# A change to a kernel

A Trainium2 kernel in raw Bass. Each change is traced through the code before it is run; then its result is given, and at the end why.

## The inputs

From the reference program:

~~~python
kernel_name = 'mk_seq_preln_d1_jaxref_r8_c625b3'
~~~

The reference program's inputs, by name, type and shape:

~~~text
L0_attn_x: float32 [4, 1024, 256]
L0_attn_Wqa: float32 [256, 64]
L0_attn_Wqb: float32 [64, 3072]
L0_attn_Wkva: float32 [256, 128]
L0_attn_Wkvb: float32 [64, 4096]
L0_attn_Wout: float32 [2048, 256]
L0_ffn_gate_w: float32 [64, 256]
L0_ffn_mask_up_w: float32 [8, 256, 8]
L0_ffn_gate_proj_w: float32 [8, 176, 256]
L0_ffn_up_proj_w: float32 [8, 176, 256]
L0_ffn_down_proj_w: float32 [8, 256, 176]
L0_ffn_inv_map: int32 [8, 8]
~~~

## The kernel

This version passes the check below. Parts that the changes do not touch are left out, as marked.

~~~python
import numpy as np
import concourse.bass as bass
from concourse import mybir
from contextlib import ExitStack
F32 = mybir.dt.float32
F32R = mybir.dt.float32r
BF16 = mybir.dt.bfloat16
I32 = mybir.dt.int32
ALU = mybir.AluOpType
ACT = mybir.ActivationFunctionType
AX = mybir.AxisListType
B, N, D = 4, 1024, 256
H, NOPE, VD, ROPE = 16, 128, 128, 64
QH = NOPE + ROPE
RANK = 64
P = 128
KC = D // P
NT = N // P
PAIRS = H // 2
# ... lines 20 to 23 left out
GI = G * I
MC = GI // P
GU = 2 * I
GB = 2 * P
QC = 512
NC2 = N // QC
PW = [[(4 * c + j + 1) * P for j in range(4)] for c in range(NC2)]
# ... lines 31 to 34 left out
PARTS = [4, 8]
RING = 5
OB = 4
WQ = 2 * P
def mm(nc, out, lhsT, rhs, start, stop):
    return nc.tensor.matmul(out, lhsT, rhs, start=start, stop=stop, skip_group_check=True)
# ... lines 41 to 49 left out
def attention_prepare(nc, t, ins, block):
    with ExitStack() as ctx:
        def sb(name, shape, dt=F32):
            return ctx.enter_context(nc.sbuf_tensor(name, shape, dt))
        def sem(name):
            return t.sem(name)
# ... lines 56 to 61 left out
        xTh, xTl = sb("xTh", [P, 2, KC, N], F32R), sb("xTl", [P, 2, KC, N], F32R)
        u_rot1, u_rot2 = sb("u_rot1", [P, 2, QC]), sb("u_rot2", [64, 2, QC])
        wqt = sb("wq_turned", [P, 2, 2, ROPE], F32R)
        stats, aggr = sb("stats", [P, B, NT, 6]), sb("aggr", [P, 2, NT, 2])
# ... lines 66 to 145 left out
        HEADS = list(range(4, H)) + [0, 1, 2, 3]
# ... lines 147 to 170 left out
        COUNT = {}
# ... lines 172 to 178 left out
        def before(b, n=1):
# ... lines 180 to 203 left out
        t.last_of = {x[0]: done(x) for order in (TENSOR, VECTOR, SCALAR, POOL) for x in order}
# ... lines 205 to 281 left out
        def _(pe):
# ... lines 283 to 324 left out
            def products(x):
                i = x[1]
                w = heads[:, i, :]
                pe.wait_ge(heads_loaded[i // 4], 32)
                mm(nc, ps[:, bank(x), 0:RANK], w[:, 0:P], w[:, P:P + RANK], True, True)
                return mm(nc, ps[:, bank(x), RANK:RANK + D], w[:, P + RANK:], wout[:, HEADS[i], :], True, True)
            job = {"xT_ps": transpose_x, "proj_ps": project, "values_ps": transpose_values, "prod_ps": products}
# ... lines 332 to 337 left out
        def _(act):
# ... lines 339 to 373 left out
            def products_high(x):
                i = x[1]
                h, at = HEADS[i], bank(PR(i))
# ... lines 377 to 398 left out
            job = {"turned_high": turned_high, "u_high": early_high, "in_high": in_high, "x_normal": normalize, "xT_high": input_high, "xq_high": query_input,
# ... lines 400 to 404 left out
        def _(dve):
# ... lines 406 to 408 left out
            def statistics(x):
                _, b, g = x
                dve.wait_ge(x_loaded[b % 2][g], 16 * (turn(b) // 2 + 1))
                for i in range(4):
                    nc.vector.bn_stats(stats[:, b, 4 * g + i, :], xb[b % 2][:, 4 * g + i, :]).then_inc(bn_done, 1)
# ... lines 414 to 422 left out
            def query_low(x):
                _, b, c = x
                cols = slice(c * QC, (c + 1) * QC)
# ... lines 426 to 445 left out
            def products_low(x):
                i = x[1]
                h, at = HEADS[i], bank(PR(i))
# ... lines 449 to 479 left out
            job = {"turned_low": turned_low, "u_rotated": early_rotated, "u_turned": early_turned,
# ... lines 481 to 483 left out
            for x in VECTOR:
                job[x[0]](x).then_inc(DONE[x[0]], 1)
        @block.gpsimd
        def _(pool):
            def scale(x):
                _, b, g = x
                n, at = COUNT[x], (slice(None), b % 2, slice(4 * g, 4 * g + 4))
                pool.wait_ge(*done(ST(b, g)))
                nc.gpsimd.tensor_scalar(vareps[at], aggr[at][:, :, 1], EPS, None, ALU.add).then_inc(epsilon, 1)
                nc.gpsimd.tensor_scalar(nmean[at], aggr[at][:, :, 0], -1.0, None, ALU.mult)
                pool.wait_ge(epsilon, n)
                nc.gpsimd.tensor_tensor(rstd[at], vareps[at], minus_half[:], ALU.pow).then_inc(root, 1)
# ... lines 496 to 502 left out
            def key_low(x):
                _, b, c = x
                cols = slice(c * QC, (c + 1) * QC)
# ... lines 506 to 513 left out
            job = {"u_added": early_sum, "u_low": lambda x: early_low(nc.gpsimd, x), "scale_ready": scale, "k_added": key_sum, "k_low": key_low}
            nc.gpsimd.memset(minus_half[:], -0.5)
            nc.gpsimd.memset(t.mask[:, 0:N - P], 0.0).then_inc(t.mask_cleared, 1)
            for x in POOL:
                job[x[0]](x).then_inc(DONE[x[0]], 1)
HT, HN = NT // 2, N // 2
WORDS = [5 * KC * GB, 6 * KC * GB]
PIECES = [[(a, min(a + (1024 if a < 2048 else 512), w)) for a in (0, 1024, 2048, 2560) if a < w] for w in WORDS]
FIRST_QUAD, SECOND_QUAD = (0, 2, 1), (1, 0, 2, 3)
# ... lines 523 to 531 left out
def router_state(t, ins, sb, sem):
# ... lines 533 to 538 left out
    t.stats, t.aggr, t.rstd = sb("f_stats", [P, HT, 6]), sb("f_aggr", [P, HT, 2]), sb("f_rstd", [P, HT])
# ... lines 540 to 548 left out
    t.xTh, t.xTl, t.sT = t.qh, t.ql, t.xq
# ... lines 550 to 554 left out
    t.xn_ready, t.xT_ps, t.xT_h, t.xT_l = sem("f_xn_ready"), sem("f_xT_ps"), sem("f_xT_h"), sem("f_xT_l")
    t.lg_ps, t.lg_sub, t.lg_exp, t.w_sel = sem("logits_ps"), sem("logits_shifted"), sem("logits_exp"), sem("w_selected")
    t.wT_ps, t.wT_sb = sem("wselT_ps"), sem("wselT_sb")
    t.fl_ps, t.fl_sub, t.fl_exp = sem("flat_ps"), sem("flat_shifted"), sem("flat_exp")
    t.soft_rdy, t.sT_ps, t.sT_rdy = sem("soft_ready"), sem("sT_ps"), sem("sT_ready")
    t.first_high, t.first_low = sem("first_quad_high"), sem("first_quad_low")
    t.mu_loaded, t.x2_stored = sem("mask_up_loaded"), sem("x2_stored")
    t.mw_ps, t.mw_h, t.mw_rdy = sem("mw_ps"), sem("mw_high"), sem("mw_ready")
    t.mw_zero, t.mw_l, t.mass_turned, t.mass_kept = sem("mw_zero"), sem("mw_low"), sem("mass_turned"), sem("mass_kept")
# ... lines 564 to 566 left out
def early_experts(nc, t):
    with ExitStack() as ctx:
        def sb(name, shape, dt=F32):
            return ctx.enter_context(nc.sbuf_tensor(name, shape, dt))
        t.wth, t.wtl = [], []
        t.x2.append(sb("x2_1", [P, HT, D]))
        t.mu4 = sb("mu4", [P, KC, G, 4 * GS])
        for q in range(2):
            t.wth.append(sb(f"wth_{q}", [P, WORDS[q]], F32R))
            t.wtl.append(sb(f"wtl_{q}", [P, WORDS[q]], F32R))
        t.x2.append(sb("x2_2", [P, HT, D]))
        t.mwh, t.mw = sb("mwh", [P, 2, MASK_WORDS], F32R), sb("mw", [P, 2, MASK_WORDS], F32R)
    t.raw[0].append(t.raw_third)
    t.raw[1].append(t.v32[:, 1].rearrange("p t c -> p (t c)"))
def half_cols(H):
    return slice(H % 2 * HN, (H % 2 + 1) * HN)
def load_experts(nc, t, ins, q, pieces):
    for (a, b), raw in list(zip(PIECES[q], t.raw[q]))[pieces]:
        nc.sync.dma_start(raw, ins["gate_up"][:, q * WORDS[0] + a:q * WORDS[0] + b]).then_inc(t.gu_loaded[q], 16)
# ... lines 586 to 591 stand in the diff
    return w[q][:, first:first + GB].rearrange("p (u c) -> p u c", u=2)[:, :, rows]
def mask_windows(q):
    pure = [(4 * q + gg, 6 * q + gg, 0, P, 0) for gg in range(4)]
    mixed = {}
    for m, at in [(10, GB)] + [(5, GB + 96)] if q else [(4, GB)]:
        for gg in range(4):
            mixed[m, gg] = (4 * q + gg, m, 0, 48, at)
        for g, rows, _ in MEMBERS[m]:
            mixed[m, g % 4] = (g, m, min(rows.start, P - 48), 48, at)
# ... lines 601 to 606 left out
        for g, m, first, width, at in mask_windows(q):
# ... lines 608 to 614 left out
def mask_low(nc, t, q, bank):
    nc.vector.wait_ge(t.mw_h, q + 1)
    nc.vector.scalar_tensor_tensor(out=t.mw[:, q, mask_words(q)], in0=bank[:, mask_words(q)], scalar=t.hl_sign[:, 1:2],
                                   in1=t.mwh[:, q, mask_words(q)].bitcast(F32), op0=ALU.mult, op1=ALU.add)        .then_inc(t.mw_l, 1)
# ... lines 619 to 621 left out
def mask_spread(nc, t, q):
    nc.gpsimd.wait_ge(t.mw_l, q + 1)
    nc.gpsimd.wait_ge(t.mw_zero, 2 * q + 2)
    copied = MASK_DONE[4] if q else 0
    for m in (5, 6, 7, 8, 9, 10) if q else range(5):
        for g, rows, _ in MEMBERS[m]:
            row = slice(32 * (g % 4), 32 * (g % 4) + 32)
            if m in MIXED:
                at = GB + 96 if m == 5 else GB
                first = rows.start - min(rows.start, P - 48)
# ... lines 632 to 642 left out
    to = t.mass_dram[H % 2].rearrange("g (t a i) -> a (g t) i", a=4, i=32)
    for a in range(4):
        nc.sync.dma_start(to[a], t.massT[32 * a:32 * a + 32, :]).then_inc(t.mass_kept, 16)
def first_quad_high(nc, t, n):
    (a, b), raw = PIECES[0][n], t.raw[0][n]
    nc.scalar.wait_ge(t.gu_loaded[0], 16 * len(PIECES[0]))
    nc.scalar.copy(t.wth[0][:, a:b], raw).then_inc(t.first_high, 1)
def first_quad_low(nc, t, n):
    (a, b), raw = PIECES[0][n], t.raw[0][n]
    nc.vector.wait_ge(t.first_high, FIRST_QUAD.index(n) + 1)
    nc.vector.tensor_tensor(t.wtl[0][:, a:b], raw, t.wth[0][:, a:b].bitcast(F32), ALU.subtract).then_inc(t.first_low, 1)
def load_router(nc, t, ins):
    nc.sync.dma_start(t.x2[0][:], t.x2_dram.rearrange("b (t p) d -> b p t d", p=P)[0][:, 0:HT, :])\
        .then_inc(t.x2_loaded[0], 16)
    nc.sync.dma_start(t.gw_raw[:], ins["gate_w"]).then_inc(t.r_loaded, 16)
    nc.sync.dma_start(t.hl_sign[:], ins["hl_sign"]).then_inc(t.r_loaded, 16)
    nc.sync.dma_start(t.eid[:], ins["eid"]).then_inc(t.r_loaded, 16)
    nc.sync.dma_start(t.inv_raw[:], ins["inv_map"].partition_broadcast(P)).then_inc(t.r_loaded, 16)
# ... lines 661 to 666 left out
def router_tensor(nc, t, H, part, bank):
    pe = nc.tensor
    if part in (0, 1):
        k, xn = part, t.xn_others if H else t.xn_first
        if k == 0:
            pe.wait_ge(t.xn_ready, HT * (H + 1))
            if H >= 1:
                pe.wait_ge(t.sT_rdy, 2 * H)
        elif H >= 1:
            pe.wait_ge(t.xT_l, 2 * H + 1)
        for i in range(HT):
            last = pe.transpose(bank[:, i * P:(i + 1) * P], xn[:, i, k * P:(k + 1) * P], t.ident[:])
        last.then_inc(t.xT_ps, 1)
    elif part == 2:
        pe.wait_ge(t.xT_l, 2 * H + 2)
        if H == 0:
            pe.wait_ge(t.gw_l, 1)
        for i in range(HT):
            tok = slice(H % 2 * HN + i * P, H % 2 * HN + (i + 1) * P)
            for k in range(KC):
                mm(nc, bank[:, 2 * i * E:2 * (i + 1) * E], t.xTh[:, k, tok],
                   t.gw[:, k].rearrange("p a e -> p (a e)"), k == 0, False)
                last = mm(nc, bank[:, 2 * i * E:(2 * i + 1) * E], t.xTl[:, k, tok], t.gw[:, k, 0], False, k == KC - 1)
        last.then_inc(t.lg_ps, 1)
    elif part == 3:
        pe.wait_ge(t.w_sel, H + 1)
        for i in range(HT // 2):
            last = pe.transpose(bank[:, i * P:(i + 1) * P], t.wsel[:, 2 * i:2 * i + 2, :].rearrange("p t e -> p (t e)"),
                                t.ident[:])
        last.then_inc(t.wT_ps, 1)
    elif part == 4:
        pe.wait_ge(t.wT_sb, H + 1)
        for i in range(HT):
            last = mm(nc, bank[:, i * E:(i + 1) * E], t.wselT[:, i // 2, :], t.onehot[:, i % 2, :], True, True)
        last.then_inc(t.fl_ps, 1)
    else:
        q = part - 5
        if q == 0:
            pe.wait_ge(t.soft_rdy, 4 * H + 4)
        else:
            pe.wait_ge(t.sT_rdy, 2 * H + 1)
        for i in range(HT):
            src = t.sst[:, i * G + 4 * q:i * G + 4 * q + 4, :].rearrange("p g s -> p (g s)")
            last = pe.transpose(bank[:, i * P:(i + 1) * P], src, t.ident[:])
        last.then_inc(t.sT_ps, 1)
def router_scalar(nc, t, H, part, bank):
    act = nc.scalar
    if part in (0, 1):
        act.wait_ge(t.xT_ps, 2 * H + part + 1)
        act.copy(t.xTh[:, part, half_cols(H)], bank).then_inc(t.xT_h, 1)
# ... lines 717 to 722 left out
    elif part == 4:
        act.wait_ge(t.fl_sub, H + 1)
# ... lines 725 to 728 left out
def router_vector(nc, t, H, part, bank):
# ... lines 730 to 738 left out
    if part == 0:
        dve.wait_ge(t.x2_loaded[H % 3], 16 * (H // 3 + 1))
        for i in range(HT):
            dve.bn_stats(t.stats[:, i, :], t.x2[H % 3][:, i, :]).then_inc(t.st1, 1)
# ... lines 743 to 745 left out
        for i in range(HT):
            dve.bn_aggr(t.aggr[:, i, :], t.stats[:, i, :]).then_inc(t.st2, 1)
    elif part in (1, 2):
        k = part - 1
        dve.wait_ge(t.xT_h, 2 * H + k + 1)
        dve.tensor_tensor(t.xTl[:, k, half_cols(H)], bank, t.xTh[:, k, half_cols(H)].bitcast(F32),
                          ALU.subtract).then_inc(t.xT_l, 1)
# ... lines 753 to 773 left out
    elif part == 6:
# ... lines 775 to 785 left out
        dve.tensor_tensor(lgf, lgf, t.r8[:].unsqueeze(2).to_broadcast([P, HT * G, GS]), ALU.subtract)\
            .then_inc(t.fl_sub, 1)
# ... lines 788 to 820 left out
    to = t.xn_others if H else t.xn_first
    nc.gpsimd.tensor_scalar(to[:, i, :], t.x2[H % 3][:, i, :], t.aggr[:, i, 0:1], t.rstd[:, i:i + 1], ALU.subtract,
                            ALU.mult).then_inc(t.xn_ready, 1)
def attention(nc, t, ins, block):
    with ExitStack() as ctx:
        def sb(name, shape, dt=F32):
            return ctx.enter_context(nc.sbuf_tensor(name, shape, dt))
        def sem(name):
            return t.sem(name)
        qh, ql, rot1, mask = t.qh, t.ql, t.rot1, t.mask
        pT = [sb("pT_first", [P, 2, BLOCKS[0], 4 * S32]), None]
        probs = sb("probs", [P, RING, N])
        pT[1] = sb("pT_second", [P, 2, BLOCKS[1], 4 * S32])
        acc = sb("acc", [P, 2, NT, D])
        o32 = sb("o32", [P, NC2, QC])
        oh, ol = sb("oh", [P, N], F32R), sb("ol", [P, N], F32R)
        rot2 = sb("rot2", [64, 2, QC])
        vrep = sb("vrep", [P, 2, N // S32, RANK])
# ... lines 839 to 845 stand in the diff
        keys_loaded = [sem("keys_even_loaded"), sem("keys_odd_loaded")]
        values_loaded = [sem("values_even_loaded"), sem("values_odd_loaded")]
        acc_loaded = [sem("x_even_loaded"), sem("x_odd_loaded")]
        x2_stored, mask_loaded, mask_cleared = t.x2_stored, t.mask_loaded, t.mask_cleared
# ... lines 850 to 857 left out
        pv_done = sem("pv_done")
        o_sb, o_high, o_low = sem("o_in_sbuf"), sem("o_high"), sem("o_low")
        y_ps, y_added = sem("y_ps"), sem("y_added")
# ... lines 861 to 866 left out
        def PV(c, part):
            return ("p", c, part)
        def Y(c, i):
            return ("y", c, i)
# ... lines 871 to 892 left out
        def O(c):
            return ("o", c)
        def OHIGH(c):
            return ("ohigh", c)
        def OLOW(c):
            return ("olow", c)
        def ACC(c, i):
            return ("acc", c, i)
# ... lines 901 to 940 left out
        AFTER_EXPERTS = [x for x in VECTOR if x[0] == "max" and x[1] == 1][2]
        def R(part):
            return ("router", part)
        LAST = B * PAIRS
# ... lines 945 to 958 stand in the diff
            if x[0] in ("q", "raw", "sw", "rot", "high", "low"):
                return 1 if x[1] == 0 else 0
            if x[0] in ("s", "max", "exp", "tr"):
                return 0
            if x[0] in ("y", "acc"):
# ... lines 964 to 978 left out
        def scalar_body(r):
            return body(SCALAR, SCALAR_FIRST, SCALAR_LAST, r)
        def pool_body(r):
            return [] if r < 0 else body(POOL, POOL_FIRST, POOL_LAST, r)
        def sync_body(r):
            return body(SYNC, SYNC_FIRST, SYNC_LAST, r)
        SS = [x for x in TENSOR if x[0] == "s"]
        COUNT, KINDS = {}, {}
# ... lines 987 to 993 stand in the diff
            return COUNT[x, r]
        def of(kind, x):
            return (kind,) + x[1:]
        def at_pair(x, pair):
            return count(x, pair - age(x))
        def last_of(kind, c, pair):
            return max(at_pair(x, pair) for x in TENSOR + VECTOR + SCALAR if x[0] == kind and x[1] == c)
# ... lines 1001 to 1005 left out
        def rot_slot(x, r):
            return (count(of("raw", x), r) - 1) % 2
        def bank_of(x, r):
            return (BANK_LAST if r == LAST else BANK_FIRST if r == 0 else BANK)[x]
        def banks_of(x, r):
            if x[0] == "p":
# ... lines 1012 to 1018 stand in the diff
            users = set()
            for bank in banks_of(x, r):
                n = USERS[bank].index((x, r))
# ... lines 1022 to 1027 left out
        def rotate(eng, x, r):
            _, c, a = x
            n, k = count(x, r), rot_slot(x, r)
            cols = slice(c * QC, (c + 1) * QC)
            eng.wait_ge(q_swapped[k], 32 * ((count(of("raw", x), r) + 1) // 2))
            eng.tensor_tensor(rot2[:, k, :], rot2[:, k, :], t.sinT[:, cols], ALU.mult).then_inc(q_turned, 1)
            eng.tensor_tensor(rot1[0:64, k, :], rot1[0:64, k, :], t.cosT[0:64, cols], ALU.mult).then_inc(q_turned, 1)
            eng.wait_ge(q_turned, 2 * n)
            eng.tensor_tensor(rot1[0:64, k, :], rot1[0:64, k, :], rot2[:, k, :], ALU.add).then_inc(q_add, 1)
        def query_low(eng, x, r):
            _, c, a = x
            cols = slice(c * QC, (c + 1) * QC)
            eng.wait_ge(q_high, count(HIGH(c, a), r))
# ... lines 1041 to 1046 left out
        def _(sp):
            def keep_inverses(x, r):
                c, pair = x[1], r + age(x)
                if pair > 0:
                    sp.wait_ge(o_sb, at_pair(O(c), pair - 1))
                sp.wait_ge(l_turned, count(INV(c), r))
# ... lines 1053 to 1060 left out
            def swap(x, r):
                k = rot_slot(x, r)
                sp.wait_ge(q_raw, count(of("raw", x), r))
                sp.dma_start(rot2[0:32, k, :], rot1[32:64, k, :]).then_inc(q_swapped[k], 16)
                sp.dma_start(rot2[32:64, k, :], rot1[0:32, k, :]).then_inc(q_swapped[k], 16)
            def load_wq(pair):
                sp.dma_start(t.wqs[:, pair % 2].bitcast(F32), t.wq_dram[pair % PAIRS]).then_inc(wq_loaded[pair % 2], 16)
            def queries_of_second_half(pair):
                sp.wait_ge(q_ps, max(at_pair(Q(1, a), pair) for a in range(2)))
            def scores_of(pair):
                sp.wait_ge(s_ready, max(last_of("s", c, pair) for c in range(NC2)))
            def load_keys(b, n, half):
                keys, cols = (t.kTh, t.kTl, t.xq)[n], slice(half * QC, (half + 1) * QC)
# ... lines 1074 to 1078 left out
            def load_acc(b, n):
                tiles = slice(2 * n, 2 * n + 2)
                sp.dma_start(acc[:, 1 - b % 2, tiles, :], x_v[b][:, tiles, :]).then_inc(acc_loaded[b % 2], 16)
            def store_acc(b, n):
                tiles = slice(2 * n, 2 * n + 2)
                sp.dma_start(x2_v[b][:, tiles, :], acc[:, 1 - b % 2, tiles, :]).then_inc(x2_stored, 16)
            def all_added(pair):
                for c in range(NC2):
                    sp.wait_ge(y_added, last_of("acc", c, pair))
            def after_job(r, n):
                b, k = divmod(r, PAIRS)
                if r == 0:
                    if n == 1:
# ... lines 1092 to 1094 left out
                        for k in range(2):
                            sp.dma_start(t.wq_dram[k], t.wqs[:, k].bitcast(F32)).then_inc(wq_kept[k], 16)
# ... lines 1097 to 1112 left out
                if b in (1, 2) and n == 5 and 3 <= k <= 6:
                    sp.wait_ge(x2_stored, 64 * b)
                    load_acc(b + 1, k - 3)
                if r == LAST - PAIRS:
                    if n == 1:
                        sp.wait_ge(x2_stored, 64)
# ... lines 1119 to 1123 left out
            job = {"spw": keep_inverses, "spr": spread_inverses, "sw": swap}
            for kind in ("proj_ps", "u_low", "x_normal", "scale_ready", "prod_low", "rope_low"):
                sp.wait_ge(*t.last_of[kind])
            for r in BODIES:
                if 1 <= r and r + 1 < LAST:
# ... lines 1129 to 1131 left out
                    if r == 1:
                        sp.wait_ge(t.wq_stored, 16 * (PAIRS - 2))
# ... lines 1134 to 1140 left out
                if r in (PAIRS + 1, 2 * PAIRS + 1):
                    sp.wait_ge(pv_done, last_of("p", 1, r - 2))
# ... lines 1143 to 1145 left out
                if r == LAST - 1:
                    queries_of_second_half(LAST - 2)
                    load_experts(nc, t, ins, 0, slice(2, 3))
                    sp.wait_ge(pv_done, last_of("p", 0, LAST - 1))
                    sp.dma_start(t.x2[1][:], x2_v[0][:, HT:2 * HT, :]).then_inc(t.x2_loaded[1], 16)
                    sp.dma_start(t.mu4[:], ins["mask_up_w"]).then_inc(t.mu_loaded, 16)
            scores_of(LAST - 1)
            queries_of_second_half(LAST - 1)
            load_experts(nc, t, ins, 1, slice(0, 4))
# ... lines 1155 to 1163 stand in the diff
                def banks_free(x):
                    for bank in banks_of(x, r):
                        if USERS[bank][0] == (x, r):
                            for reader in t.bank_free[bank]:
                                pe.wait_ge(*reader)
                    for y, rr in bank_users(x, r):
                        if y[0] == "s":
                            pe.wait_ge(e_done, count(of("exp", y), rr))
                        elif y[0] == "q":
                            pe.wait_ge(q_raw, count(of("raw", y), rr))
                        elif y[0] == "p":
                            pe.wait_ge(o_sb, count(O(y[1]), rr))
                        elif y[0] == "y":
                            pe.wait_ge(y_added, count(of("acc", y), rr))
# ... lines 1178 to 1184 left out
                def q_job(x):
# ... lines 1186 to 1190 left out
                    else:
                        pe.wait_ge(*t.last_of["prod_low"])
# ... lines 1193 to 1197 left out
                def s_job(x):
# ... lines 1199 to 1203 left out
                    else:
                        pe.wait_ge(q_split, at_pair(LOW(c, a), r))
                    banks_free(x)
                    w, off = PW[c][j], place(c, j)
                    at = at_of(x, r)
                    tok = slice((4 * c + j) * P, (4 * c + j + 1) * P)
# ... lines 1210 to 1217 left out
                def pv_job(x):
                    _, c, part = x
                    pair = r + age(x)
                    if part == 0:
# ... lines 1222 to 1224 left out
                        pe.wait_ge(p_turned, last_of("tr", c, pair))
# ... lines 1226 to 1238 left out
                    last.then_inc(pv_done, 1)
                def y_job(x):
                    _, c, i = x
                    pair = r + age(x)
                    pe.wait_ge(o_low, at_pair(OLOW(c), pair))
                    banks_free(x)
                    for k in range(2):
                        tok = slice((4 * c + 2 * i + k) * P, (4 * c + 2 * i + k + 1) * P)
                        out = banks[:, bank_of(x, r), k * D:(k + 1) * D]
                        for n, (o, w) in enumerate(((oh, t.w2h), (oh, t.w2l), (ol, t.w2h))):
                            last = mm(nc, out, o[:, tok], w[:, pair % PAIRS, :], n == 0, n == 2)
                    last.then_inc(y_ps, 1)
                def router_job(x):
                    part = x[1]
                    if part in (0, 1):
                        banks_free(x)
# ... lines 1255 to 1263 stand in the diff
                run(r)
        @block.scalar
        def _(act):
            def run(r):
                def raw_job(x):
                    _, c, a = x
                    act.wait_ge(q_ps, count(Q(c, a), r))
                    n = count(x, r)
                    if n > 2:
                        y, rr = next(z for z in RAWS if count(*z) == n - 2)
                        act.wait_ge(q_split, count(of("low", y), rr))
                    nc.scalar.copy(rot1[:, rot_slot(x, r), :], banks[:, bank_of(Q(c, a), r), :]).then_inc(q_raw, 1)
                def high_job(x):
                    _, c, a = x
                    pair = r + age(x)
                    act.wait_ge(q_add, count(ROT(c, a), r))
                    if pair > 0:
                        act.wait_ge(s_ready, max(at_pair(y, pair - 1) for y in SS if y[1:3] == (c, a)))
                    nc.scalar.copy(qh[:, a, c * QC:(c + 1) * QC], rot1[:, rot_slot(x, r), :]).then_inc(q_high, 1)
                def exp_job(x):
                    _, c, a, j = x
                    w, at = PW[c][j], at_of(S(c, a, j), r)
                    if r > 0:
                        act.wait_ge(l_inv, at_pair(INV(c), r - 1))
                    before = slot_before(x, r)
                    if before:
                        act.wait_ge(p_turned, count(of("tr", before[0]), before[1]))
                    act.wait_ge(m_ready, count(MAX(c, a, j), r))
# ... lines 1292 to 1294 left out
                def ohigh_job(x):
                    _, c = x
                    pair = r + age(x)
                    act.wait_ge(o_sb, count(O(c), r))
                    if pair > 0:
                        act.wait_ge(y_ps, max(at_pair(Y(c, i), pair - 1) for i in range(2)))
                    nc.scalar.copy(oh[:, c * QC:(c + 1) * QC], o32[:, c, :]).then_inc(o_high, 1)
                def router_job(x):
                    router_scalar(nc, t, 0, x[1], router_bank(x[1]))
                def mask_job(x):
                    mask_high(nc, t, 0, banks[:, BANK_LAST[MASK], :])
                def quad_job(x):
                    act.wait_ge(p_turned, last_of("tr", 1, LAST - 1))
                    act.wait_ge(pv_done, last_of("p", 0, LAST - 1))
                    first_quad_high(nc, t, x[1])
                job = {"raw": raw_job, "high": high_job, "exp": exp_job, "ohigh": ohigh_job, "router": router_job,
# ... lines 1311 to 1317 left out
            act.wait_ge(*t.last_of["prod_ps"])
# ... lines 1319 to 1322 left out
        def _(dve):
            def run(r):
                def max_job(x):
                    _, c, a, j = x
                    at = at_of(S(c, a, j), r)
# ... lines 1328 to 1330 left out
                    dve.wait_ge(s_ready, count(S(c, a, j), r))
# ... lines 1332 to 1335 left out
                def turn_job(x):
                    _, c, a, j = x
                    w = PW[c][j]
                    dve.wait_ge(e_done, count(EXP(c, a, j), r))
                    if r > 0:
                        dve.wait_ge(pv_done, last_of("p", c, r - 1))
                    if r == 0 and c == 1:
                        dve.wait_ge(t.wq_stored, 16 * (PAIRS - 2))
                        for kind in ("proj_ps", "rope_high", "turned_high", "in_high", "k_low", "k_high"):
                            dve.wait_ge(*t.last_of[kind])
# ... lines 1346 to 1348 left out
                def inv_job(x):
                    _, c = x
                    pair = r + age(x)
                    dve.wait_ge(e_done, last_of("exp", c, pair))
# ... lines 1353 to 1356 left out
                    dve.wait_ge(l_inv, count(x, r))
                    nc.vector.transpose(linv_t[:, c, :], linv[:, c, :]).then_inc(l_turned, 1)
                def o_job(x):
                    _, c = x
                    pair = r + age(x)
                    dve.wait_ge(pv_done, last_of("p", c, pair))
                    dve.wait_ge(l_sb[c], 32 * (pair + 1))
                    if pair > 0:
                        dve.wait_ge(o_low, at_pair(OLOW(c), pair - 1))
                    nc.vector.tensor_tensor(by_token(o32[:, c, :]),
                                            banks[:, OB:OB + 4, 0:4 * S32].rearrange("p a (j i) -> p a j i", j=4),
                                            by_token(linv_b[:, c, :]), ALU.mult).then_inc(o_sb, 1)
                def acc_job(x):
# ... lines 1370 to 1375 left out
                    dve.wait_ge(y_ps, count(Y(c, i), r))
                    nc.vector.tensor_tensor(to, banks[:, bank_of(Y(c, i), r), :], to, ALU.add).then_inc(y_added, 1)
# ... lines 1378 to 1382 left out
                def router_job(x):
                    part = x[1]
                    if part == 1:
                        dve.wait_ge(s_ready, max(last_of("s", c, LAST - 1) for c in range(NC2)))
                        dve.wait_ge(m_ready, max(last_of("max", c, LAST - 1) for c in range(NC2)))
# ... lines 1388 to 1391 left out
                def mask_job(x):
# ... lines 1393 to 1395 left out
                job = {"max": max_job, "tr": turn_job, "inv": inv_job, "o": o_job, "acc": acc_job,
# ... lines 1397 to 1408 left out
        def _(pool):
            def run(r):
# ... lines 1411 to 1414 left out
                def olow_job(x):
                    _, c = x
                    cols = slice(c * QC, (c + 1) * QC)
                    pool.wait_ge(o_high, count(OHIGH(c), r))
# ... lines 1419 to 1424 left out
                def zero_job(x):
                    pool.wait_ge(t.first_low, len(PIECES[0]))
                    mask_clear(nc, t, 0)
                job = {"rot": rot_job, "low": low_job, "olow": olow_job, "stats": stats_job, "zero": zero_job}
                for x in pool_body(r):
                    job[x[0]](x)
                    if r == LAST - 1 and x == [y for y in pool_body(r) if y[0:2] == ("low", 1)][-1]:
                        pool.wait_ge(q_ps, max(at_pair(Q(1, a), LAST - PAIRS - 1) for a in range(2)))
                        router_root(nc, t, 0)
                        for i in range(HT):
                            router_norm(nc, t, 0, i)
# ... lines 1436 to 1449 stand in the diff
        sb("filler", [P, EARLY_AT - 2 * SLOTS * HN - MC * D])
# ... lines 1451 to 1459 stand in the diff
        gu_h, gu_lv, gu_lp = sem("gate_up_high"), sem("gate_up_low_by_vector"), sem("gate_up_low_by_pool")
        d_h, d_l = sem("down_high"), sem("down_low")
        x_loaded, x_stored = t.x2_loaded, [sem(f"f_x_stored_{k}") for k in range(3)]
        mass_loaded = [sem(f"mass_{m}_loaded") for m in range(MC)]
# ... lines 1464 to 1470 stand in the diff
            return range(4 * q, min(4 * q + 4, MC))
        def tok(H):
            return slice(H % 2 * HN, (H % 2 + 1) * HN)
# ... lines 1474 to 1476 left out
        def router_parts(at, n):
            H, m = divmod(n, MC)
# ... lines 1479 to 1484 left out
        def _(sp):
            def half(v, H, tiles=slice(0, HT)):
                first = H % 2 * HT
# ... lines 1488 to 1490 left out
            def store(H, tiles=slice(0, HT)):
                sp.wait_ge(o_ready, HT * H + tiles.stop)
                sp.dma_start(half(out_v, H, tiles), x2[H % 3][:, tiles, :]).then_inc(x_stored[H % 3], 16)
            def spread_mass(H, m):
                if H > 0:
                    sp.wait_ge(weighted, (H - 1) * MC + m + 1)
                for g, rows, _ in MEMBERS[m]:
                    row = t.mass_dram[H % 2, g]
# ... lines 1499 to 1510 stand in the diff
                    if H + 2 < HALVES:
                        sp.wait_ge(x_stored[(H - 1) % 3], 16 * ((H - 1) // 3 + 1))
                        load(H + 2)
                keep_mass(nc, t, H + 1)
                sp.wait_ge(t.mass_kept, 64 * (H + 2))
                for m in range(MC):
# ... lines 1517 to 1523 left out
        @block.tensor
        def _(pe):
            def products(n, u):
                H, m = divmod(n, MC)
                if m == 0:
# ... lines 1529 to 1537 stand in the diff
                if u == 0 and m in (0, 5):
                    pe.wait_ge(t.sT_rdy, 2 * H + (1 if m == 0 else 2))
                if u == 0 and H == 0:
                    pe.wait_ge(t.mw_rdy, MASK_DONE[m])
                for q, e in entries:
                    last = mm(nc, banks[:, 2 * (n % 2) + u, :], t.mwz[q][e][:, u * P:(u + 1) * P], t.sT[:, q, tok(H)],
                              False, (q, e) == entries[-1])
                last.then_inc((gate_ps, up_ps)[u], 1)
            def down(n):
# ... lines 1547 to 1552 stand in the diff
                for i in range(HT):
                    for j, (a, w) in enumerate(((aTh, dh), (aTh, dl), (aTl, dh))):
                        last = mm(nc, y_of(i), a[:, n % SLOTS, i * P:(i + 1) * P], w[:, m, :], m == 0 and j == 0 and i % 2 == 0,
                                  m == MC - 1 and j == 2)
                last.then_inc(d_done, 1)
            def parts(n):
                for H, part in router_parts(PE_AT, n):
                    router_tensor(nc, t, H, part, r_bank)
            for n in range(TOTAL + LAG):
# ... lines 1562 to 1577 stand in the diff
                        soft(n, u)
                    parts(n)
                    if n == 2:
                        pe.wait_ge(gu_lv, 2)
                        pe.wait_ge(gu_lp, 2)
                        mask_products(nc, t, 1, banks[:, 6, :])
                if n >= LAG:
# ... lines 1585 to 1593 stand in the diff
                act.wait_ge(down_loaded, 16)
                m = thirds(q)
                nc.scalar.copy(dh[:, m.start:m.stop, :], raw_d[:, m.start:m.stop, :]).then_inc(d_h, 1)
            def silu(n):
# ... lines 1598 to 1600 left out
                nc.scalar.activation(sg[:, n % SLOTS, :], banks[:, 2 * (n % 2), :], ACT.Silu).then_inc(silu_done, 1)
            def high(n):
                act.wait_ge(act_done, n + 1)
                if n >= SLOTS:
                    act.wait_ge(d_done, n - SLOTS + 1)
                nc.scalar.copy(aTh[:, n % SLOTS, :], act_sb[:, n % SLOTS, :]).then_inc(aT_h, 1)
# ... lines 1607 to 1618 stand in the diff
                if n in (1, 2):
                    down_high(n)
                if n == 2:
                    mask_high(nc, t, 1, banks[:, 6, :])
                parts(n)
            high(TOTAL - 1)
        @block.vector
        def _(dve):
            def second_quad_low():
                for n in (0, 2):
                    (a, b), raw = PIECES[1][n], t.raw[1][n]
                    dve.wait_ge(gu_h, SECOND_QUAD.index(n) + 1)
# ... lines 1631 to 1650 left out
            def add_up(H):
                dve.wait_ge(d_done, (H + 1) * MC)
                for i in range(HT):
                    tile = x2[H % 3][:, i, :]
                    nc.vector.tensor_tensor(tile, y_of(i), tile, ALU.add).then_inc(o_ready, 1)
            def parts(n):
                for H, part in router_parts(DVE_AT, n):
                    router_vector(nc, t, H, part, r_bank)
# ... lines 1659 to 1665 stand in the diff
                if n == 0:
                    down_low(0)
                if n > 0:
                    low(n - 1)
                if n in (2, 3):
                    down_low(n - 1)
                if n == 2:
                    mask_low(nc, t, 1, banks[:, 6, :])
# ... lines 1674 to 1679 left out
        def _(pool):
            def second_quad_low():
                for n in (1, 3):
                    (a, b), raw = PIECES[1][n], t.raw[1][n]
                    pool.wait_ge(gu_h, SECOND_QUAD.index(n) + 1)
# ... lines 1685 to 1712 left out
def build(nc, ins, out):
    with ExitStack() as ctx:
# ... lines 1715 to 1722 left out
        def shared(name, shape, dt=F32):
            return ctx.enter_context(nc.sbuf_tensor(name, shape, dt))
        def sem(name):
            return ctx.enter_context(nc.semaphore(name))
        with nc.sbuf_tensor("raw_numbers", [P, 10 * N], F32) as raw:
            t.early_x = [raw[:, 2 * N * k:2 * N * (k + 1)] for k in range(2)]
            t.early_xn = raw[:, 8 * N:9 * N]
            t.raw = [[raw[:, (4 + q) * N:(5 + q) * N], raw[:, (6 + q) * N:(7 + q) * N],
                      raw[:, (8 + q) * N + HN:(9 + q) * N]] for q in range(2)]
            t.raw[0].pop()
        t.qh, t.ql = shared("qh", [P, 2, N], F32R), shared("ql", [P, 2, N], F32R)
        t.kTh, t.kTl = shared("kTh", [P, 2, N], F32R), shared("kTl", [P, 2, N], F32R)
        t.xq, t.v32 = shared("xq", [P, 2, N], F32R), shared("v32", [P, 2, NT, RANK])
# ... lines 1736 to 1757 stand in the diff
    ang = (np.arange(N, dtype=np.float32)[:, None] * theta[None, :]).astype(np.float64)
    cos, sin = np.cos(ang).T.astype(np.float32), np.sin(ang).T.astype(np.float32)
    p = np.arange(P)
    return {
        "ident": np.eye(P, dtype=np.float32),
        "mask": np.where(p[None, :] > p[:, None], NEG, 0.0).astype(np.float32),
        "cos": np.ascontiguousarray(np.concatenate([cos, cos, np.ones((64, N), np.float32)])),
# ... lines 1765 to 1768 left out
def kernel(L0_attn_x, L0_attn_Wqa, L0_attn_Wqb, L0_attn_Wkva, L0_attn_Wkvb, L0_attn_Wout, L0_ffn_gate_w,
# ... lines 1770 to 1798 left out
    ins, feed = {}, {}
    for k, v in arrays.items():
        ins[k] = nc.dram_tensor(f"in_{k}", v.shape, mybir.dt.from_np(v.dtype), kind="ExternalInput").ap()
# ... lines 1802 to 1806 left out
~~~

## The check

Each version is built for the chip and then run in the instruction-level simulator with its race detector on. The run must end, and the outputs must be finite and agree with the reference within bounds. A version can fail by a data race, a semaphore race, a deadlock, NaN or inf, wrong values, a read of memory that it has not written, or a refusal by the build. The simulator fills memory that was never written with NaN and refuses most reads of bytes that still belong to an earlier tile.

## Change 1, to the kernel above

~~~diff
--- before.py
+++ after.py
@@ -586,6 +586,10 @@
 def columns(w, m, k, u):
     first = ((m % 5 if m < 10 else 5) * KC + k) * GB + u * P
     return w[m // 5 if m < 10 else 1][:, first:first + P]
+def expert_products(nc, t, bank, m, u, cols):
+    for k in range(KC):
+        for j, (x, w) in enumerate(((t.xTh, t.wth), (t.xTh, t.wtl), (t.xTl, t.wth))):
+            mm(nc, bank, columns(w, m, k, u), x[:, k, cols], k == 0 and j == 0, False)
 def both_columns(w, m, k, rows):
     q = 0 if m < 5 else 1
     first = ((m - 5 * q) * KC + k) * GB
@@ -839,7 +843,7 @@
         nmax, lsum, linv = sb("nmax", [P, 2, 2, 4]), sb("lsum", [P, 2, 2, 4]), sb("linv", [P, 2, 32])
         linv_t = sb("linv_t", [P, 2, 32])
         linv_b = sb("linv_b", [P, 2, QC])
-        banks = ctx.enter_context(nc.psum_tensor("aps", [P, 8, 512], F32))
+        banks = t.banks
         sps = banks[:].rearrange("p b n -> p (b n)")
         wq_loaded = [sem("wq_even_loaded"), sem("wq_odd_loaded")]
         wq_kept = [sem("wq_0_kept"), sem("wq_1_kept")]
@@ -945,14 +949,17 @@
         MASK, STATS, ZERO = ("mask",), ("stats",), ("zero",)
         def QUAD(n):
             return ("quad", n)
-        TENSOR_LAST = [R(0), R(1), PV(1, 0), R(2), Y(0, 0), Y(0, 1)] + [PV(1, n) for n in range(1, PARTS[1])] + \
-            [R(3), R(4), MASK, Y(1, 0), Y(1, 1)]
+        def F(u):
+            return ("first", u)
+        TENSOR_LAST = [R(0), R(1), PV(1, 0), R(2), Y(0, 0), Y(0, 1), PV(1, 1), PV(1, 2), PV(1, 3), PV(1, 4), R(3),
+                       PV(1, 5), R(4), PV(1, 6), PV(1, 7), MASK, F(0), F(1), Y(1, 0), Y(1, 1)]
         VECTOR_LAST = [INV(1), R(1), R(2), STATS, ACC(0, 0), ACC(0, 1), R(3), R(4), R(5), QUAD(0), QUAD(2), QUAD(1),
-                       O(1), R(6), MASK, ACC(1, 0), ACC(1, 1)]
-        SCALAR_LAST = [R(0), R(1), QUAD(0), QUAD(2), QUAD(1), R(2), R(3), OHIGH(1), MASK, R(4)]
-        POOL_LAST = [STATS, OLOW(1), ZERO]
+                       R(6), O(1), R(7), MASK, ACC(1, 0), ACC(1, 1)]
+        SCALAR_LAST = [R(0), R(1), QUAD(0), QUAD(2), QUAD(1), R(2), R(3), R(4), OHIGH(1), MASK]
+        POOL_LAST = [STATS, ZERO, OLOW(1)]
         SYNC_LAST = [KEEP(1), SPREAD(1)]
-        BANK_LAST = {R(0): 2, R(1): 3, R(2): 2, R(3): 3, R(4): 3, MASK: 5, Y(0, 0): 0, Y(0, 1): 1, Y(1, 0): 0, Y(1, 1): 1}
+        BANK_LAST = {R(0): 2, R(1): 3, R(2): 2, R(3): 3, R(4): 3, MASK: 2, Y(0, 0): 0, Y(0, 1): 1, Y(1, 0): 6, Y(1, 1): 4,
+                     F(0): 0, F(1): 1}
         def router_bank(part):
             return banks[:, BANK_LAST[R(part)], :]
         def age(x):
@@ -987,7 +994,7 @@
         for bodies in (tensor_body, vector_body, scalar_body, pool_body, sync_body):
             for r in BODIES:
                 for x in bodies(r):
-                    if x[0] not in ("router", "mask", "stats", "quad", "zero"):
+                    if x[0] not in ("router", "mask", "stats", "quad", "zero", "first"):
                         KINDS[x[0]] = KINDS.get(x[0], 0) + 1
                         COUNT[x, r] = KINDS[x[0]]
         def count(x, r):
@@ -1012,7 +1019,7 @@
                 return range(OB, OB + 4)
             return range(bank_of(x, r), bank_of(x, r) + (2 if x[0] == "s" and x[1] == 1 else 1))
         def takes_banks(x):
-            return x[0] in ("s", "q", "y", "router", "mask") or x[0] == "p" and x[2] == 0
+            return x[0] in ("s", "q", "y", "router", "mask", "first") or x[0] == "p" and x[2] == 0
         USERS = {bank: [(x, r) for r in BODIES for x in tensor_body(r) if takes_banks(x) and bank in banks_of(x, r)]
                  for bank in range(8)}
         def bank_users(x, r):
@@ -1155,9 +1162,13 @@
             sp.wait_ge(t.first_low, len(PIECES[0]))
             sp.dma_start(t.raw_d, ins["down"].rearrange("(m p) d -> p m d", p=P)).then_inc(t.down_loaded, 16)
             keep_mass(nc, t, 0)
-            all_added(LAST - 1)
-            for n in range(4):
-                store_acc(B - 1, n)
+            def finish():
+                all_added(LAST - 1)
+                for n in range(4):
+                    store_acc(B - 1, n)
+            t.finish_attention = finish
+            t.values_read, t.o_read = (pv_done, last_of("p", 1, LAST - 1)), (o_sb, at_pair(O(1), LAST - 1))
+            t.all_added = (y_added, last_of("acc", 1, LAST - 1))
         @block.tensor
         def _(pe):
             def run(r):
@@ -1255,9 +1266,14 @@
                     router_tensor(nc, t, 0, part, router_bank(part))
                 def mask_job(x):
                     pe.wait_ge(t.first_low, len(PIECES[0]))
-                    pe.wait_ge(o_sb, count(O(1), r))
                     mask_products(nc, t, 0, banks[:, BANK_LAST[MASK], :])
-                job = {"q": q_job, "s": s_job, "p": pv_job, "y": y_job, "router": router_job, "mask": mask_job}
+                def first_job(x):
+                    banks_free(x)
+                    pe.wait_ge(t.first_low, len(PIECES[0]))
+                    pe.wait_ge(t.xT_l, 2)
+                    expert_products(nc, t, banks[:, bank_of(x, r), :], 0, x[1], slice(0, HN))
+                job = {"q": q_job, "s": s_job, "p": pv_job, "y": y_job, "router": router_job, "mask": mask_job,
+                       "first": first_job}
                 for x in tensor_body(r):
                     job[x[0]](x)
             for r in BODIES:
@@ -1436,14 +1452,14 @@
             nc.gpsimd.memset(t.minus_half[:], -0.5)
             for r in BODIES:
                 run(r)
-def ffn(nc, t, ins, out):
+def ffn(nc, t, ins, out, block):
     HALVES = 2 * B
     TOTAL, LAG, SLOTS = HALVES * MC, 2, 3
     with ExitStack() as ctx:
         def sb(name, shape, dt=F32):
             return ctx.enter_context(nc.sbuf_tensor(name, shape, dt))
         def sem(name):
-            return ctx.enter_context(nc.semaphore(name))
+            return t.sem(name)
         raw_d, down_loaded = t.raw_d, t.down_loaded
         sb("down_here", [P, MC * D])
         sg, act_sb = sb("sg", [P, SLOTS, HN]), sb("act_sb", [P, SLOTS, HN])
@@ -1451,9 +1467,10 @@
         sb("early", [P, EARLY_WORDS])
         dh, dl = sb("dh", [P, MC, D], F32R), sb("dl", [P, MC, D], F32R)
         aTh, aTl = sb("aTh", [P, SLOTS, HN], F32R), sb("aTl", [P, SLOTS, HN], F32R)
+        sb("behind_turned", [P, 256])
         mass_b = sb("mass_b", [P, MC, HN])
         x2 = t.x2
-        banks = ctx.enter_context(nc.psum_tensor("fps", [P, 8, 512], F32))
+        banks = t.banks
         r_bank = banks[:, 7, :]
         def y_of(i):
             return banks[:, 4 + i // 2, i % 2 * D:(i % 2 + 1) * D]
@@ -1464,7 +1481,6 @@
         gate_ps, up_ps, silu_done, weighted, act_done = (sem("gate_ps"), sem("up_ps"), sem("silu_done"), sem("silu_weighted"),
                                                          sem("act_done"))
         aT_h, aT_l, d_done, o_ready = sem("aT_high"), sem("aT_low"), sem("down_done"), sem("out_ready")
-        block = ctx.enter_context(nc.Block())
         x2_v = t.x2_dram.rearrange("b (t p) d -> b p t d", p=P)
         out_v = out.rearrange("b (t p) d -> b p t d", p=P)
         def thirds(q):
@@ -1499,12 +1515,14 @@
                     sp.dma_start(mass_b[rows, m, :], row.partition_broadcast(rows.stop - rows.start))\
                         .then_inc(mass_loaded[m], 16)
             sp.wait_ge(t.mass_kept, 64)
+            sp.wait_ge(*t.values_read)
             for m in range(4):
                 spread_mass(0, m)
+            t.finish_attention()
             load(2)
-            sp.wait_ge(t.x2_stored, 64 * B)
             for m in range(4, MC):
                 spread_mass(0, m)
+            sp.wait_ge(t.x2_stored, 64 * B)
             for H in range(HALVES - 1):
                 if H > 0:
                     store(H - 1)
@@ -1529,9 +1547,7 @@
                     pe.wait_ge(t.xT_l, 2 * H + 2)
                 if n >= 2:
                     pe.wait_ge((silu_done, act_done)[u], n - 1)
-                for k in range(KC):
-                    for j, (x, w) in enumerate(((t.xTh, t.wth), (t.xTh, t.wtl), (t.xTl, t.wth))):
-                        mm(nc, banks[:, 2 * (n % 2) + u, :], columns(w, m, k, u), x[:, k, tok(H)], k == 0 and j == 0, False)
+                expert_products(nc, t, banks[:, 2 * (n % 2) + u, :], m, u, tok(H))
             def soft(n, u):
                 H, m = divmod(n, MC)
                 entries = SOFT[m]
@@ -1547,6 +1563,8 @@
                 H, m = divmod(n, MC)
                 if H == 0 and m % 4 == 0:
                     pe.wait_ge(d_l, m // 4 + 1)
+                if n == 0:
+                    pe.wait_ge(*t.all_added)
                 if m == 0 and H > 0:
                     pe.wait_ge(o_ready, HT * H)
                 pe.wait_ge(aT_l, n + 1)
@@ -1562,16 +1580,17 @@
                 if n == 1:
                     continue
                 if n == 0:
-                    for k in (0, 1):
-                        products(0, k)
+                    pe.wait_ge(*t.o_read)
+                    router_tensor(nc, t, 0, 5, r_bank)
+                    pe.wait_ge(t.mw_l, 1)
                     products(1, 0)
-                    router_tensor(nc, t, 0, 5, r_bank)
+                    for u in range(2):
+                        soft(0, u)
+                    pe.wait_ge(t.fl_sub, 1)
                     products(1, 1)
-                    for k in (0, 1):
-                        for u in range(2):
-                            soft(k, u)
-                        if k == 0:
-                            router_tensor(nc, t, 0, 6, r_bank)
+                    router_tensor(nc, t, 0, 6, r_bank)
+                    for u in range(2):
+                        soft(1, u)
                 elif n < TOTAL:
                     for u in range(2):
                         products(n, u)
@@ -1585,9 +1604,10 @@
                     down(n - LAG)
         @block.scalar
         def _(act):
-            def second_quad_high():
+            def second_quad_high(pieces):
+                act.wait_ge(*t.values_read)
                 act.wait_ge(t.gu_loaded[1], 16 * len(PIECES[1]))
-                for n in SECOND_QUAD:
+                for n in pieces:
                     (a, b), raw = PIECES[1][n], t.raw[1][n]
                     nc.scalar.copy(t.wth[1][:, a:b], raw).then_inc(gu_h, 1)
             def down_high(q):
@@ -1607,12 +1627,14 @@
             def parts(n):
                 for H, part in router_parts(ACT_AT, n):
                     router_scalar(nc, t, H, part, r_bank)
-            second_quad_high()
             router_scalar(nc, t, 0, 5, r_bank)
+            second_quad_high(SECOND_QUAD[0:2])
             router_scalar(nc, t, 0, 6, r_bank)
+            second_quad_high(SECOND_QUAD[2:4])
             for n in range(TOTAL):
                 silu(n)
                 if n == 0:
+                    act.wait_ge(t.x2_stored, 64 * B)
                     down_high(0)
                 if n > 0:
                     high(n - 1)
@@ -1659,7 +1681,6 @@
                 H, m = divmod(n, MC)
                 if m == 8 and H + 2 < HALVES:
                     router_vector(nc, t, H + 2, 0, r_bank)
-            router_vector(nc, t, 0, 7, None)
             second_quad_low()
             for n in range(TOTAL):
                 gate(n)
@@ -1736,22 +1757,23 @@
         t.cosT, t.mask, t.rot1 = shared("cosT", [P, N]), shared("mask_row", [P, N]), shared("rot1", [P, 2, QC])
         router_state(t, ins, shared, sem)
         t.values_stored, t.mask_loaded, t.mask_cleared = sem("values_stored"), sem("mask_loaded"), sem("mask_cleared")
-        with ExitStack() as sems, ExitStack() as at:
+        with ExitStack() as sems, nc.Block() as block:
             t.sem = lambda name: sems.enter_context(nc.semaphore(name))
-            def sb(name, shape, dt=F32):
-                return at.enter_context(nc.sbuf_tensor(name, shape, dt))
-            with nc.sbuf_tensor("raw_third", [P, 2 * WQ], F32) as raw:
-                t.raw_third = raw[:]
-            with nc.sbuf_tensor("raw_down", [P, MC, D], F32) as raw:
-                t.raw_d = raw[:]
-            t.wqs = sb("wqs", [P, 2, 2, WQ], F32R)
-            t.sinT = sb("sinT", [64, N])
-            t.w2h, t.w2l = sb("w2h", [P, PAIRS, D], F32R), sb("w2l", [P, PAIRS, D], F32R)
-            early_experts(nc, t)
-            block = at.enter_context(nc.Block())
-            attention_prepare(nc, t, ins, block)
-            attention(nc, t, ins, block)
-        ffn(nc, t, ins, out)
+            with ExitStack() as at:
+                def sb(name, shape, dt=F32):
+                    return at.enter_context(nc.sbuf_tensor(name, shape, dt))
+                with nc.sbuf_tensor("raw_third", [P, 2 * WQ], F32) as raw:
+                    t.raw_third = raw[:]
+                with nc.sbuf_tensor("raw_down", [P, MC, D], F32) as raw:
+                    t.raw_d = raw[:]
+                t.wqs = sb("wqs", [P, 2, 2, WQ], F32R)
+                t.sinT = sb("sinT", [64, N])
+                t.w2h, t.w2l = sb("w2h", [P, PAIRS, D], F32R), sb("w2l", [P, PAIRS, D], F32R)
+                early_experts(nc, t)
+                attention_prepare(nc, t, ins, block)
+                t.banks = sems.enter_context(nc.psum_tensor("banks", [P, 8, 512], F32))
+                attention(nc, t, ins, block)
+            ffn(nc, t, ins, out, block)
 def constants():
     j = np.arange(ROPE // 2)
     theta = (10000.0 ** (-2.0 * j / ROPE)).astype(np.float32)
~~~

### Trace

1. Hunks in order.
   - `expert_products` factors out the gate/up matmul loop.
   - `attention` takes `t.banks` in place of its own PSUM tensor.
   - The last-body lists gain `F(0)`, `F(1)` and vector `R(7)`. ZERO moves before OLOW(1), scalar R(4) before OHIGH(1). MASK moves to bank 2, Y(1,0) to 6, Y(1,1) to 4, F to 0 and 1.
   - "first" is excluded from COUNT and added to `takes_banks`.
   - The last stores become `t.finish_attention`, and wait pairs are published on `t`.
   - `mask_job` loses its `o_sb` wait and `first_job` appears.
   - `ffn` shares the block, the semaphores and the banks. It gains a 256-word pad before `mass_b`, new SP, PE and ACT orders, and loses vector's `R(7)` call.
   - `build` nests one Block over everything.

2. The largest effect is that no block end now separates attention from ffn, while the SBUF of the two still overlaps. Each early ffn write needs a wait that covers it.
   Sizes in words from the `at` base: wqs 0..1024, sinT 1024..2048, w2h 2048..4096, w2l 4096..6144.
   In ffn, with `MC` = 11 (masks run to m = 10): down_here 0..2816, sg 2816..4352, act_sb 4352..5888.
   The last pair is 31 and 31 % 8 = 7, so Y(1,·) reads w2h at 3840..4096 and w2l at 5888..6144. The w2l part lies past act_sb.
   Can sg slot 2 (3840..4352) be written while Y(1,·) reads w2h? `silu(2)` follows products(2) and soft(2), which follow Y(1,1) on PE. The skill page on TensorE says matmuls start and complete in program order, so this closes.

3. dh, dl, aTh and aTl lie behind the early area, over the end of the second pT, acc and the o buffers.
   `down_high(0)` now follows `act.wait_ge(t.x2_stored, 64 * B)`, so all four batches' stores have landed and therefore every ACC is done. high(0) comes later on ACT, at n = 1. The low half of aT follows `aT_h`. `down_low` is unseen; its natural wait is `d_h`.
   The block end that was removed is replaced here.

4. wth_1 and wtl_1 lie over probs and the second pT.
   `second_quad_high` begins with `act.wait_ge(*t.values_read)`, which is the count of the last ("p",1,·). That count implies the transposes that read probs. The low parts wait on `gu_h`.
   x2_2 is loaded after `t.finish_attention()`, which issues only after `y_added`. Pair 31's PV reads are over by then.
   For load(2), the source is batch 1, and SP has already waited on `x2_stored` 64·2 in the third batch's bodies.

5. mass_b: m 0..3 wait on `values_read`, so they are meant to lie in rot2 and vrep. m 4..10 go out after all_added, so after O(1) has read linv_b.
   The `x2_stored` wait moved behind them. Could they overwrite acc while the last stores read it? dh, dl (2816 each), aTh, aTl (1536 each) and the pad put 8960 words between `early` and mass_b.
   acc, o32, oh, ol and rot2 take 4096 + 4·1024 = 8192 from acc's start. Early's end lies 1792 words before acc's start, so mass_b starts 7168 words behind acc's start, at rot2, and vrep begins 1024 words later. Its first four parts (2048 words) end inside vrep.
   `EARLY_WORDS` and `BLOCKS` are left out, so this fits but is not proved. The pad shows the same intention. The 1 KiB of growth is small against a total that cannot be formed.

6. PSUM banks.
   - F(0) and F(1): `banks_free` finds Y(0,0) and Y(0,1) in banks 0 and 1 and waits on `y_added`. ACC(0,·) stands early on vector.
   - MASK in bank 2: R(2)'s logits were there. R(3) and R(4) stand between, and R(3) waits `w_sel`, a result of those logits.
   - products(1,0) in bank 2 waits on `mw_l` 1, after mask_low read it; mask_low itself waited on `mw_h`.
   - products(1,1) in bank 3 waits on `fl_sub`. PE had already met `soft_rdy` 4 at part 5, which comes after the exponent.

7. Banks 4 to 7. PV(1) uses all four.
   `pe.wait_ge(*t.o_read)` precedes part 5 in bank 7. Y(1,0) and Y(1,1) wait through `banks_free` on O(1). down(0) waits `t.all_added` before bank 4.
   Mask 1 goes to bank 6 at n = 2, where ACC(1,0) reads. PE first waits `gu_lv` 2, raised by vector's second_quad_low after both ACCs. VectorE is strict FIFO per the skill page on PSUM, so that read is over.

8. Operands of F: the t.xTh and t.xTl columns 0:512 are ordered by `xT_l` 2 (xTl is subtracted after xTh exists). wth_0 and wtl_0 are ordered by `first_low` 3. soft(0,u) then accumulates in banks 0 and 1 with start False. No other matmul touches those banks between, so the has_written bits set by F stand.

9. Deadlock hunt, attention end.
   - PE R(4) needs vector or scalar work that precedes O(1). Vector R(6) precedes O(1) and needs only PE R(4), which stands after PV(1,5).
   - ACT R(4) needs `fl_sub` from R(6), then OHIGH(1) needs O(1). Vector R(7) after O(1) needs ACT R(4). There is no cycle.
   - Pool ZERO needs `first_low` from the QUADs, before OLOW(1). PE Y(1,0) needs OLOW(1), and nothing before it on pool waits on Y.
   - keep_mass(0) ran inside attention before R(7) was there, so its producer is an earlier vector part.

10. Deadlock hunt, ffn start.
    PE part 5, then ACT router 5 gives sT_rdy 1. PE soft(0,·) needs `mw_rdy` from pool's mask_spread(0). PE part 6 comes after it, ACT router 6 after that, and only then the last two second-quad pieces.
    Pool's second_quad_low takes piece 3, which needs `gu_h` 4. If pool ran it before mask_spread(0), the loop would close. Pool's order is in the omitted lines and cannot be judged. Spreading first is what soft(0) would want, but that is not shown.
    Vector's pieces need `gu_h` 2 and 3; PE part 6 does not need vector by then, since mask_low stands in attention.

11. Names. `router_job` on vector for part 7 picks its bank in omitted lines. R(5) already passed through there, and BANK_LAST has no R(5), so parts without an entry are accepted in some form. `o_read` uses at_pair(O(1), 31), whose count exists. All semaphores now live together, with the full number unseen. ZERO's earlier clear relies on mwz's place, also unseen.

12. Weighing: every printed crossing has a wait, and the list orders hold. What remains lies in unseen lines: pool's order, the mass_b layout, the semaphore total. The riskiest new access is the mass_b write for m 0..3, closed by `sp.wait_ge(*t.values_read)`. The forecast is a pass.

Verdict before the run: it passes the check (chance of passing: 73 in 100).

### Result

The version passed the check.

## Why change 1 passed

A near version read memory that it had not written, or went out of bounds:

~~~text
RuntimeError: Attempt to read data for psum tensor fps (id: 3) accessed memory that's potentially conflicting with
  - aps (line 846, 
~~~

From that version to this one:

~~~diff
--- before.py
+++ after.py
@@ -844,5 +844,5 @@
         linv_t = sb("linv_t", [P, 2, 32])
         linv_b = sb("linv_b", [P, 2, QC])
-        banks = ctx.enter_context(nc.psum_tensor("aps", [P, 8, 512], F32))
+        banks = t.banks
         sps = banks[:].rearrange("p b n -> p (b n)")
         wq_loaded = [sem("wq_even_loaded"), sem("wq_odd_loaded")]
@@ -1471,5 +1471,5 @@
         mass_b = sb("mass_b", [P, MC, HN])
         x2 = t.x2
-        banks = ctx.enter_context(nc.psum_tensor("fps", [P, 8, 512], F32))
+        banks = t.banks
         r_bank = banks[:, 7, :]
         def y_of(i):
@@ -1772,4 +1772,5 @@
                 early_experts(nc, t)
                 attention_prepare(nc, t, ins, block)
+                t.banks = sems.enter_context(nc.psum_tensor("banks", [P, 8, 512], F32))
                 attention(nc, t, ins, block)
             ffn(nc, t, ins, out, block)
~~~

The place that could most easily break is the ffn's first use of PSUM. With one `nc.Block()` around both halves, the ffn's matmuls run while attention's last bodies are still using the same eight banks. F(0) and F(1) are written through attention's `banks`, and `soft(0, u)` then accumulates on them through the ffn's `banks` with start False.

That works only if both names are one tensor, which `banks = t.banks` in both functions and `t.banks = sems.enter_context(nc.psum_tensor("banks", [P, 8, 512], F32))` provide. In the near version the halves allocated "aps" and "fps" separately, each of all eight banks. The message says that a read of `fps` touched memory potentially conflicting with `aps`. The rule, from the message, is that bytes still belonging to an earlier tensor may not be read under another; the likely read is of the gate or up sums that F left in `aps`, as the printed message names no instruction.

The sharing removes only the naming conflict. Order still comes from `pe.wait_ge(*t.o_read)` before bank 7, `banks_free` for F, Y(1,0) and Y(1,1), and `pe.wait_ge(*t.all_added)` before bank 4.

On a chip. No chip run of this version is shown, and a pass in the simulator leaves that open.

The trace in hindsight. The forecast was right. Steps 6 to 8 decided it: they follow the banks across the seam and note that `soft` accumulates on what F left. They do not say that this needs one tensor under one name, which the near version shows.

In step 5 "acc, o32, oh, ol and rot2 take 4096 + 4·1024 = 8192" counts acc as 4096, and `[P, 2, NT, D]` gives 2·8·256 = 4096, so the sum holds. 

Step 5 rested on the unseen `EARLY_WORDS` and `BLOCKS`. Steps 10 and 11 left pool's order, the semaphore total and mwz's place open; the pass settles these for the simulated run and the build.

To carry over. When two phases are merged into one block and the second continues sums that the first began in PSUM, check that both reach the banks through one tensor, and then that each first reuse of a bank is covered by a wait, its own or one already passed.
